# A change to a kernel

A Trainium2 kernel in raw Bass. Each change is traced through the code before it is run; then its result is given, and at the end why.

## The inputs

From the reference program:

~~~python
kernel_name = 'mk_gps_d1_gnn_r8_1d7ac7'
~~~

The reference program's inputs, by name, type and shape:

~~~text
x: float32 [6250, 256]
src: int32 [200000]
dst: int32 [200000]
L0_gnn_W: float32 [256, 256]
L0_gnn_att_src: float32 [4, 64]
L0_gnn_att_dst: float32 [4, 64]
L0_gnn_bias: float32 [256]
L0_mix_W_qkv: float32 [256, 384]
L0_mix_W_out: float32 [128, 256]
L0_mix_b_out: float32 [256]
L0_ffn_W_gat: float32 [256, 16]
L0_ffn_att_src: float32 [4, 4]
L0_ffn_att_dst: float32 [4, 4]
L0_ffn_b_gat: float32 [16]
L0_ffn_ln_gamma: float32 [16]
L0_ffn_ln_beta: float32 [16]
L0_ffn_W1: float32 [4, 256, 512]
L0_ffn_b1: float32 [4, 512]
L0_ffn_W2: float32 [4, 512, 256]
L0_ffn_b2: float32 [4, 256]
L0_ffn_edge_index: int32 [2, 131072]
~~~

## The kernel

This version passes the check below. Parts that the changes do not touch are left out, as marked.

~~~python
from contextlib import ExitStack
import concourse.bass as bass
from concourse import mybir
ALU = mybir.AluOpType
ACT = mybir.ActivationFunctionType
F32 = mybir.dt.float32
BF16 = mybir.dt.bfloat16
F32R = mybir.dt.float32r
I32 = mybir.dt.int32
U16 = mybir.dt.uint16
AX_X = mybir.AxisListType.X
RMAX = bass.bass_isa.ReduceOp.max
P = 128
N = 6250
D = 256
NB = 125
BLOCKS = N // NB
# ... lines 18 to 21 left out
GH, GC = 4, 64
EDGES = 200000
EP = 128
GT = 2
CH = 98
CHUNKS = 8
GROUPS = CH * CHUNKS
# ... lines 29 to 34 stand in the diff
STEPS = -(-PAIRS // (PG * SLOTS)) * SLOTS
LISTED = (STEPS + AHEAD) * PG
LH = LISTED // 2
EL = EP * GT
WHOLE_ROWS = EDGES // EL - (CHUNKS - 1) * CH
# ... lines 40 to 43 left out
MH, MD = 4, 32
MW = MH * MD
XH, XE = 4, 4
XF = XH * XE
XROW = XF + XH
XEDGES = 131072
XT = 4
XEP = XEDGES // P
CLASSES = 10
CB = BLOCKS // CLASSES
CN = CB * NB
XSTEPS = XEP // XT + CLASSES - 1
XRING = 5
# ... lines 57 to 61 left out
class Chain:
    def __init__(self, eng, sem, base=0):
        self.eng, self.sem, self.base, self.n = eng, sem, base, 0
    def also(self, ins):
        ins.then_inc(self.sem, 1)
        self.n += 1
    def link(self, ins):
        self.also(ins)
        self.eng.wait_ge(self.sem, self.base + self.n)
TURNS = (slice(0, 3 * P), slice(3 * P, 6 * P), slice(6 * P, 8 * P))
def sort_units():
# ... lines 73 to 75 left out
    rows = [("up", 1 << j) for j in reversed(range(whole))]
    turn = [("turn", n) for n in range(len(TURNS))]
# ... lines 78 to 81 left out
SORT = sort_units()
OPS = {"sign": 1, "mixed": 4, "up": 2, "turn": 1, "ends": 13, "list": 6, "decode": 12}
MOVES = {"mixed": 1, "up": 1}
SORT_DONE = [sum(OPS[kind] for kind, *_ in SORT[:n]) for n in range(len(SORT) + 1)]
SORT_ROOM = [sum(MOVES.get(kind, kind == "turn" and of == [2]) for kind, *of in SORT[:n]) % 2
             for n in range(len(SORT))]
SORT_OPS = SORT_DONE[-1]
# ... lines 89 to 91 left out
    V = nc.vector
# ... lines 93 to 97 left out
    V = nc.vector
    ch.also(V.tensor_tensor(y[:, :, 0, :], x[:, :, 0, :], x[:, :, 1, :], ALU.min))
    ch.also(V.tensor_tensor(y[:, :, 1, :], x[:, :, 0, :], x[:, :, 1, :], ALU.max))
def each_block(eng, step):
    SOME = 6
    trips = (BLOCKS - 4) // SOME
# ... lines 104 to 110 left out
def bcast(ap, axis, n):
    shape = list(ap.shape)
    shape.insert(axis, n)
    return ap.unsqueeze(axis).to_broadcast(shape)
def three_parts(nc, ch, x, parts):
    V = nc.vector
# ... lines 117 to 130 left out
    V = nc.vector
# ... lines 132 to 139 left out
def build(nc, x, src, dst, W, att_src, att_dst, gbias, W_qkv, W_out, b_out, W_gat, xatt_src, xatt_dst, b_gat,
# ... lines 141 to 146 left out
    with ExitStack() as whole:
        def scope(ctx):
            def sb(name, shape, dt=F32):
                return ctx.enter_context(nc.sbuf_tensor(name, shape, dt))
            def ps(name, shape):
                return ctx.enter_context(nc.psum_tensor(name, shape, F32))
            def sem(name):
                return ctx.enter_context(nc.semaphore(name))
            return sb, ps, sem
        sb, _, sem = scope(whole)
# ... lines 157 to 159 left out
        zeros = sb("zeros", [P, ROW])
# ... lines 161 to 175 left out
        with ExitStack() as first:
            fsb, _, _ = scope(first)
# ... lines 178 to 180 left out
            with ExitStack() as inner:
                isb, _, _ = scope(inner)
# ... lines 183 to 186 left out
                step_group, step_block = listed[0:1, 0:LISTED], listed[32:33]
# ... lines 188 to 209 left out
def tables(nc, scope, x, src, dst, W, att_src, att_dst, xedges, table, x_room, ident, ones, zeros, node, agg, sd_all,
# ... lines 211 to 216 left out
    with ExitStack() as ctx:
        sb, ps, _ = scope(ctx)
        def sem(name):
            used.append(nc.alloc_semaphore(name))
            return used[-1]
        rows = sb("rows", [CH, 2, CHUNKS, EL], I32)
# ... lines 223 to 260 left out
        XB = BLOCKS // XCH
# ... lines 262 to 273 left out
        chain = sem("tables_chain")
# ... lines 275 to 287 left out
        def _(sp):
# ... lines 289 to 308 left out
        def _(pool):
            G = nc.gpsimd
            loose = {"allow_small_or_imprecise_dtypes": True}
            G.memset(rows[:, 0, CHUNKS - 1, :], NOWHERE).then_inc(rows_cleared, 1)
            G.memset(rows[:, 1, CHUNKS - 1, :], 0).then_inc(rows_cleared, 1)
# ... lines 314 to 323 left out
            G.memset(zeros[:], 0.0).then_inc(others_set, 1)
            G.iota(node[:], [[1, NB]], base=0, channel_multiplier=0, **loose).then_inc(others_set, 1)
            G.iota(steps[:, 0:XSTEPS], [[1, XSTEPS]], base=0, channel_multiplier=0, **loose).then_inc(others_set, 1)
# ... lines 327 to 329 left out
        def _(dve):
            V = nc.vector
            ch = Chain(dve, chain)
            def measure(c):
                dve.wait_ge(x_loaded[c], 32)
                bs = slice(c * XB, (c + 1) * XB)
                for n in range(c * XB, (c + 1) * XB):
                    ch.also(V.bn_stats(stats[:, n, :], x_room[0:NB, n, :]))
                dve.wait_ge(chain, ch.n)
                mean_and_variance(nc, ch, stats[:, bs, :], mean[:, bs], rstd[:, bs])
                V.tensor_copy(stats[:, bs, 0], rstd[:, bs]).then_inc(var_ready, 1)
            def invert(c):
                bs = slice(c * XB, (c + 1) * XB)
# ... lines 343 to 352 left out
            V.tensor_scalar(rowsf[:, 0], rows[:, 0], 1.0, None, ALU.mult).then_inc(spread[0], 1)
            V.tensor_scalar(rowsf[:, 1], rows[:, 1], float(N - 1), None, ALU.min).then_inc(spread[1], 1)
            dve.wait_ge(spread[0], 1)
            V.tensor_reduce(ext[:, 0, :], rowsf[:, 0, :, :], AX_X, ALU.max).then_inc(largest, 1)
            ch.link(V.tensor_reduce(ext[:, 1, :], rowsf[:, 0, :, :], AX_X, ALU.min))
            dve.wait_ge(weights_in, 48)
            for n in range(2):
                ch.link(V.tensor_tensor(wprod, w_ext[:, :, 0:D], bcast(att[:, n, :], 1, KC), ALU.mult))
                V.reduce_sum(w_ext[:, :, D + n * GH:D + (n + 1) * GH], wprod.rearrange("p k (h c) -> p k h c", h=GH),
                             AX_X).then_inc(att_folded, 1)
# ... lines 363 to 425 left out
        def _(act):
# ... lines 427 to 446 left out
            def root(c):
                bs = slice(c * XB, (c + 1) * XB)
                act.wait_ge(var_ready, c + 1)
                nc.scalar.activation(rstd[:, bs], stats[:, bs, 0], ACT.Sqrt, bias=eps[:]).then_inc(std_ready, 1)
# ... lines 451 to 455 left out
            for n in range(BLOCKS):
# ... lines 457 to 462 left out
                nc.scalar.copy(sd_all[:, n, 0:2 * GH], psH[:, n % U, D:WIDE]).then_inc(h_kept, 1)
# ... lines 464 to 466 left out
        def _(pe):
# ... lines 468 to 479 left out
            def turn(n):
                pe.wait_ge(normed, n + 1)
                for c in range(KC):
                    last = nc.tensor.transpose(psT[:, n % U, c * NB:(c + 1) * NB], xn[:, n % XN, c * P:(c + 1) * P],
                                               ident[0:NB, 0:NB])
                last.then_inc(turned, 1)
# ... lines 486 to 510 left out
def edges(nc, scope, x, W_qkv, W_out, b_out, gbias, table, xmix, x_room, ident, ones, zeros, node, sd_all, ad_b,
          ex_self, topall, agg, src_i, dst_f, neg_base, step_group, step_block, sweeps, keys, spare, late,
          steps, signs, entries, cls_rel, xs_i, lo_all, hi_all, row):
    with ExitStack() as ctx:
        sb, ps, sem = scope(ctx)
        idx = sb("idx", [EP, SLOTS, ST], I32)
        rel = sb("rel", [EP, SLOTS, ST])
        msg = sb("msg", [EP, SLOTS, ST, ROW])
        hot = sb("hot", [EP, SLOTS, ST, NB])
        hotT = sb("hotT", [NB, 2, ST, EP], BF16)
# ... lines 521 to 527 left out
        kmaxs = sb("kmaxs", [MW, BLOCKS // 2])
# ... lines 529 to 532 left out
        context = sb("context", [MW, MW + 1])
# ... lines 534 to 541 left out
        ex_use = sb("ex_use", [NB, BLOCKS, GH])
        live = sb("live", [NB, 1])
        ext = [spare[:, 720 + n * 2:722 + n * 2] for n in range(3)]
        ext_i = spare[:, 726:728].bitcast(I32)
        step_of_row = steps[:, XSTEPS:]
        stepno = steps[:, 0:XSTEPS]
        below = spare[:, XEP - XSTEPS:].bitcast(BF16).rearrange("p (h k) -> p h k", h=2)
# ... lines 549 to 559 stand in the diff
        gathered = [[sem(f"gathered{u}_{j}") for j in range(ST)] for u in range(SLOTS)]
        assert BLOCKS * (STEPS // SLOTS) * 16 < 65536
        hot_ready = sem("hot_ready")
# ... lines 563 to 568 stand in the diff
        weighed = sem("weighed")
        summed = sem("summed")
        added = sem("added")
        chain = sem("edge_chain")
        moved = sem("moved")
# ... lines 574 to 580 left out
        part_taken = sem("part_taken")
        part_chain = sem("part_chain")
        sort_chain = sem("sort_chain")
# ... lines 584 to 586 left out
        ks_ready = sem("ks_ready")
        kx_ready = sem("kx_ready")
        xs_loaded = [sem(f"xs_loaded{h}") for h in range(2)]
        xin_loaded = [sem(f"xin_loaded{h}") for h in range(2)]
        xo_stored = [sem(f"xo_stored{h}") for h in range(2)]
# ... lines 592 to 599 stand in the diff
        TAKES = {"max": {1: 1, 3: 1, 5: 1}, "max_end": {1: 1, 3: 1, 4: 1}, "context": {1: 1, 2: 1, 4: 1, 5: 1},
                 "context_end": {0: MH, 1: 1, 2: 1, 3: 1, 4: 1}, "mix": {1: 2, 4: 2}, "none": {}}
        assert BLOCKS == 2 * (3 * 8 + 1) == 2 * 25 and TRIPS == 70
        FIRST_TAKE = {}
        taken = 0
        for name, _, trips in PARTS:
            FIRST_TAKE.setdefault(name, taken)
            taken += trips * sum(TAKES[name].values())
        ALL_TAKES = taken
        def takes_done(s, part, t, u):
            per = sum(TAKES[part].values())
            return s * ALL_TAKES + t * per + (FIRST_TAKE[part] + sum(c for w, c in TAKES[part].items() if w <= u))
        SORT_AT = {}
        for name, first_trip, trips in PARTS:
            for k in range(first_trip * SLOTS, (first_trip + trips) * SLOTS):
# ... lines 615 to 620 stand in the diff
        def count(eng):
            return eng.value_load(sweeps[0:1, 0:1], min_val=1, max_val=BLOCKS)
        @block.sync
        def _(sp):
            sp.dma_start(qkv[:], W_qkv.rearrange("(c p) n -> p c n", p=P)).then_inc(mix_loaded, 16)
# ... lines 626 to 643 left out
            with sp.Fori(0, n_sweeps) as s:
                for h in range(2):
                    load_turned(h, h)
                with sp.Fori(0, BLOCKS // 2 - 1) as t:
                    for h in range(2):
                        sp.wait_ge(part_taken, takes_done(s, "context", t, (1, 4)[h]))
                        load_turned(t * 2 + (2 + h), h)
                sp.wait_ge(part_taken, takes_done(s, "context", BLOCKS // 2 - 1, 4))
# ... lines 652 to 655 left out
                with sp.Fori(0, BLOCKS // 2 - 1) as t:
                    for h in range(2):
                        sp.wait_ge(part_taken, takes_done(s, "mix", t, (1, 4)[h]))
# ... lines 659 to 664 left out
                    sp.sem_inc(xo_free, 1)
                for h in range(2):
                    sp.wait_ge(part_taken, takes_done(s, "mix", BLOCKS // 2 - 1, (1, 4)[h]))
# ... lines 668 to 670 left out
                sp.sem_inc(xo_free, 1)
        @block.gpsimd
        def _(pool):
            nc.gpsimd.memset(v_t[:, MW:], 1.0).then_inc(mix_set, 1)
# ... lines 675 to 679 left out
            with pool.Fori(0, n_sweeps) as s:
                with pool.Fori(0, TRIPS) as i:
                    for u in range(SLOTS):
                        pool.wait_ge(staged, s * (STEPS + AHEAD) + i * SLOTS + (u + 1))
                        pool.sem_inc(opened, 1)
                        for j in range(ST):
                            nc.gpsimd.indirect_dma_start(
                                msg[:, u, j, :], None, table[:, :],
                                bass.IndirectOffsetOnAxis(ap=idx[:, u, j:j + 1], axis=0)).then_inc(gathered[u][j], 16)
        @block.scalar
        def _(act):
# ... lines 691 to 705 left out
            def step(s, part, first, t, u):
                k = t * SLOTS + (first * SLOTS + u)
                act.wait_ge(logits, s * STEPS + k + 1)
                nc.scalar.activation(w_p, lg[:, u, :, :], ACT.Exp).then_inc(weights, 1)
                nc.scalar.activation(msg[:, u, :, D:ROW], lg[:, u, :, :], ACT.Exp).then_inc(weights_kept, 1)
# ... lines 711 to 737 left out
        def _(dve):
            V = nc.vector
            V.tensor_copy(node_p, node[0:EP, :]).then_inc(node_kept, 1)
            dve.wait_ge(node_kept, 1)
            dve.sem_inc(moved, 1)
            ch = Chain(dve, shift_chain)
            ch.link(V.memset(live[:], 1.0))
            ch.link(V.tensor_tensor(s_self[:], as_all, ad_m[:, :, 0:GH], ALU.add))
            ch.link(V.scalar_tensor_tensor(s_self[:], s_self[:], SLOPE, s_self[:], ALU.mult, ALU.max))
            ch.link(V.tensor_tensor(s_top, ad_m[:, :, 0:GH], bcast(topall[:], 1, BLOCKS), ALU.add))
            ch.link(V.scalar_tensor_tensor(s_top, s_top, SLOPE, s_top, ALU.mult, ALU.max))
            ch.link(V.scalar_tensor_tensor(ad_m[:, :, GH:], s_self[:], SPREAD, s_top, ALU.add, ALU.min))
            V.tensor_tensor(s_self[:], s_self[:], ad_m[:, :, GH:], ALU.subtract).then_inc(self_shifted, 1)
            dve.wait_ge(self_shifted, 1)
            three_parts(nc, Chain(dve, shift_split), ad_m, ad_b)
# ... lines 753 to 777 stand in the diff
                done = takes_done(s, part, t, u)
                links = Chain(dve, part_chain, s * PART_LINKS)
                if part == "max":
                    take_max(t * 3 + u // 2).then_inc(part_taken, 1)
                if part == "max_end" and u == 1:
                    links.link(take_max(24))
                    dve.wait_ge(part_taken, done - 1)
                    links.link(V.tensor_reduce(peak[:], kmaxs[:], AX_X, ALU.max))
                    V.tensor_scalar(diag, ident[:], peak[:], -1.0, ALU.mult, ALU.mult).then_inc(part_taken, 1)
                links.n = 2
                if part == "max_end" and u == 3:
                    V.tensor_copy(nrow[:], part_of(NB, MW)).then_inc(part_taken, 1)
                if part == "max_end" and u == 4:
                    dve.wait_ge(part_taken, done - 1)
# ... lines 792 to 794 left out
                    V.tensor_copy(wqT, part_of(MW, D)).then_inc(part_taken, 1)
                if part == "context" and u % 3 == 1:
                    V.tensor_tensor(ks[:], part_of(NB, MW), nrow[:], ALU.add).then_inc(ks_ready, 1)
                    V.tensor_copy(v_t[:, 0:MW], part_of(NB, MW, MW)).then_inc(part_taken, 1)
                if part == "context" and u % 3 == 2:
                    dve.wait_ge(part_taken, done - 1)
                    V.tensor_tensor(context[:], context[:], part_of(MW, MW + 1), ALU.add).then_inc(part_taken, 1)
                links.n = 4
                if part == "context_end" and u == 0:
                    dve.wait_ge(part_taken, done - MH)
                    links.link(V.reciprocal(rk[:], context[:, MW:]))
                    for h in range(MH):
                        at = slice(h * MD, (h + 1) * MD)
                        V.tensor_scalar(cbd[at, at], context[at, at], rk[at, :], float(MD) ** -0.5, ALU.mult,
                                        ALU.mult).then_inc(part_taken, 1)
                if part == "context_end" and u == 1:
                    V.tensor_copy(cbdT, part_of(MW, MW)).then_inc(part_taken, 1)
                if part == "context_end" and u == 2:
                    V.tensor_copy(m_sb, part_of(MW, D)).then_inc(part_taken, 1)
                if part == "context_end" and u in (3, 4):
                    V.tensor_copy(meff[u - 3], part_of(P, D)).then_inc(part_taken, 1)
                if part == "mix":
                    h = u // 3
                    dve.wait_ge(xin_loaded[h], s * (32 * (BLOCKS // 2)) + t * 32 + 32)
# ... lines 819 to 825 stand in the diff
            def decode(s, ch, quarter):
                kept = keys[:].bitcast(U16).rearrange("c (h j p a) -> c p h j a", h=2, j=XT, a=2)
                of = slice(quarter * 32, (quarter + 1) * 32)
                cols = slice(quarter * 64, (quarter + 1) * 64)
                xd, q, t = [spare[:, n * 256:(n + 1) * 256] for n in range(3)]
                wide = "c (p h j) -> c p h j"
                def listed(tile):
                    return tile[:, cols, :].rearrange("c s j -> c (s j)")
                ch.link(V.tensor_copy(listed(xs_i).rearrange(wide, h=2, j=XT), kept[:, of, :, :, 0]))
# ... lines 835 to 838 left out
            def sort(s, ch, n):
                kind, *of = SORT[n]
                here, there = rooms(n)
                dve.wait_ge(sort_chain, s * SORT_OPS + SORT_DONE[n])
# ... lines 843 to 851 left out
                if kind == "turn":
                    cols = TURNS[of[0]]
# ... lines 854 to 862 left out
                if kind == "list":
                    at, cls = [spare[:, a * XSTEPS:(a + 1) * XSTEPS] for a in range(2)]
                    dve.wait_ge(xo_free, s * (BLOCKS // 2) + (BLOCKS // 2 + 1))
                    ch.link(V.tensor_scalar(at, part_of(P, XSTEPS), float(XEP // XT - 1), None, ALU.min))
                    ch.link(V.tensor_tensor(cls, stepno, at, ALU.subtract))
                    ch.link(V.tensor_scalar(cls, cls, float(CLASSES - 1), None, ALU.min))
                    ch.also(V.tensor_copy(entries[0:1], cls[0:1]))
                    ch.also(V.tensor_copy(entries[32:33], at[32:33]))
                    ch.link(V.tensor_scalar(cls_rel[:], cls, -float(CB), None, ALU.mult))
                if kind == "decode":
# ... lines 873 to 879 stand in the diff
                ch.link(V.reduce_sum(look[:], psD[:, 0:BESIDE].rearrange("p (j s f) -> p j f s", j=ST, s=3), AX_X))
                ch.link(V.tensor_tensor(lg[:, u, :, :], msg[:, u, :, D:ROW], look[:, :, 0:GH], ALU.add))
# ... lines 882 to 896 stand in the diff
                one_hot(2, s * (STEPS + AHEAD) + 3)
                sorting = Chain(dve, sort_chain, s * SORT_OPS)
                for part, first_trip, trips in PARTS:
                    for t in range(trips):
# ... lines 901 to 907 stand in the diff
                dve.wait_ge(hotT_ready, (s + 1) * (STEPS + 2))
                dve.wait_ge(added, (s + 1) * ((STEPS + 1) * PG) + 1)
                V.tensor_scalar(neg_base[:], neg_base[:], float(-NB), None, ALU.add).then_inc(moved, 1)
                V.tensor_scalar(step_block, step_block, 1, None, ALU.add).then_inc(moved, 1)
                V.memset(live[:], 0.0).then_inc(moved, 1)
                dve.wait_ge(moved, 3 * s + 4)
        @block.tensor
        def _(pe):
            pe.sem_inc(summed, AHEAD)
            pe.sem_inc(added, 1)
            pe.sem_inc(xo_free, 1)
# ... lines 919 to 923 left out
            def turn(u, done, free):
                pe.wait_ge(hot_ready, done)
                if free is not None:
                    pe.wait_ge(hotT_ready, free)
                for j in range(ST):
                    last = nc.tensor.transpose(psT[:, j * EP:(j + 1) * EP], hot[:, u, j, :],
                                               ident[0:EP, 0:EP])
                last.then_inc(hot_turned, 1)
            def blocks_of(at):
                return [pe.value_load(step_block[0:1, bass.ds(at * PG + (PG + n), 1)], min_val=0, max_val=BLOCKS - 1)
                        for n in range(PG)]
            def pick(bs, u, done):
                pe.wait_ge(hotT_ready, done)
                for j in range(ST):
# ... lines 938 to 946 stand in the diff
                                            x_room[:, bass.ds(pair * 2, 2), c * NB:(c + 1) * NB], start=c == 0,
                                            stop=c == KC - 1)
                return last
            def make(s, part, t, u):
                if part == "max" and u % 2 == 0:
                    return make_max(t * 3 + u // 2)
                if part == "max_end" and u == 0:
                    return make_max(24)
                if part == "max_end" and u == 2:
                    return nc.tensor.matmul(beside(NB, MW), ones[0:MW, 0:NB], diag, start=True, stop=True)
                if part == "max_end" and u == 3:
                    for c in range(KC):
                        last = nc.tensor.transpose(beside(MW, P, c * P), qkv[:, c, 0:MW], ident[:])
                    return last
                h = u // 3
                if part == "context" and u % 3 == 0:
                    pe.wait_ge(xs_loaded[h], s * (16 * BLOCKS) + t * 16 + 16)
                    for c in range(KC):
                        last = nc.tensor.matmul(beside(NB, 2 * MW), xs[:, h, c * NB:(c + 1) * NB], qkv[:, c, MW:],
                                                start=c == 0, stop=c == KC - 1)
                    return last
                if part == "context" and u % 3 == 1:
                    pe.wait_ge(kx_ready, s * BLOCKS + t * 2 + (u // 3 + 1))
                    return nc.tensor.matmul(beside(MW, MW + 1), kx[0:NB], v_t[:], start=True, stop=True)
                if part == "context_end" and u == 0:
                    return nc.tensor.transpose(beside(MW, MW), cbd, ident[:])
                if part == "context_end" and u == 1:
                    return nc.tensor.matmul(beside(MW, D), cbdT, wout[:], start=True, stop=True)
                if part == "context_end" and u in (2, 3):
                    return nc.tensor.matmul(beside(P, D), wqT[:, (u - 2) * P:(u - 1) * P], m_sb, start=True,
                                            stop=True)
                if part == "mix" and u % 3 == 0:
                    pe.wait_ge(xs_loaded[h], s * (16 * BLOCKS) + t * 16 + (16 * (BLOCKS // 2) + 16))
                    for c in range(KC):
                        nc.tensor.matmul(beside(NB, D), xs[:, h, c * NB:(c + 1) * NB], meff[c], start=c == 0,
                                         stop=False)
                    return nc.tensor.matmul(beside(NB, D), ones[0:1, 0:NB], bias[:, 0, :], start=False, stop=True)
                return None
            def make_sorted(s, n):
                kind, *of = SORT[n]
                if kind not in ("turn", "list"):
                    return None
                pe.wait_ge(sort_chain, s * SORT_OPS + SORT_DONE[n])
                if kind == "list":
                    for h in range(2):
                        last = nc.tensor.matmul(beside(P, XSTEPS), ones_b, below[:, h, :], start=h == 0, stop=h == 1)
                    return last
                here, _ = rooms(n)
                cols = TURNS[of[0]]
                for c in range(cols.start, cols.stop, P):
                    last = nc.tensor.transpose(beside(P, P, c - cols.start), here[:, c:c + P], ident[:])
                return last
# ... lines 999 to 1028 stand in the diff
                    for t in range(trips):
                        for u in range(SLOTS):
                            step(s, part, first, t, u)
def nodes(nc, scope, xmix, W_gat, xatt_src, xatt_dst, xtable, x_all, ident, agg, ex_self, xnT_all, hg_all, xad_all, row):
    U = 2
    XN = 20
    SOME = 5
# ... lines 1036 to 1038 left out
    with ExitStack() as ctx:
        sb, ps, sem = scope(ctx)
# ... lines 1041 to 1057 left out
        chain = sem("chain_n")
# ... lines 1059 to 1071 left out
        def _(sp):
# ... lines 1073 to 1088 left out
        def _(dve):
# ... lines 1090 to 1100 left out
            def measure(c):
                b = slice(c * HB, (c + 1) * HB)
                dve.wait_ge(chain, ch.n)
# ... lines 1104 to 1118 left out
            for c in range(CHN):
# ... lines 1120 to 1122 left out
                if c == 0:
                    dve.wait_ge(loaded, 48)
                    for n in range(2):
                        ch.link(V.tensor_tensor(wprod[:], wg[:, :, 0:XF], bcast(att[:, n, :], 1, KC), ALU.mult))
                        V.reduce_sum(wg[:, :, XF + n * XH:XF + (n + 1) * XH],
                                     wprod[:].rearrange("p k (h e) -> p k h e", h=XH), AX_X).then_inc(att_folded, 1)
# ... lines 1129 to 1133 left out
            V.tensor_reduce(top[:], hg_all[:, :, XF:].rearrange("p b h -> p h b"), AX_X, ALU.max).then_inc(top_known, 1)
# ... lines 1135 to 1141 left out
        def _(pool):
# ... lines 1143 to 1145 left out
        def _(act):
# ... lines 1147 to 1166 left out
        def _(pe):
            def turn(n):
                pe.wait_ge(normed, n + 1)
                for c in range(KC):
                    last = nc.tensor.transpose(psT[:, n % U, c * NB:(c + 1) * NB], xn[:, n % XN, c * P:(c + 1) * P],
                                               ident[0:NB, 0:NB])
                last.then_inc(turned, 1)
# ... lines 1174 to 1185 left out
def gating_sums_and_experts(nc, scope, xs_i, lo_all, hi_all, step_i, cls_i, cls_rel, xtable, xad_all, W1, b1, W2, b2, ident, zeros, node,
                            xnT, acc, y_dram, row):
    PAIR = 2
    PN = PAIR * NB
    SPAN = 10
    TRIPS = BLOCKS // PAIR
    TAIL = range(TRIPS * SPAN, XSTEPS)
    assert SPAN % XRING == 0 and SPAN % 2 == 0
    RING = [w % XRING for w in range(SPAN)]
    TURN = [w % 3 for w in range(SPAN - 1)] + [1]
    CF = CB * 2 * XH
    CR = CB * XROW
    with ExitStack() as ctx:
        sb, ps, sem = scope(ctx)
        idx = sb("xidx", [P, XRING, XT], I32)
        msg = sb("xmsg", [P, XRING, XT, XROW])
        lg = sb("xlg", [P, XRING, XT, XH])
        hot = sb("xhot", [P, XRING, XT, NB])
        hotT = sb("xhotT", [NB, 3, XT, P])
        hi = sb("xhi", [P, XT, CB])
        prod = sb("xprod", [P, XT, CB, 2 * XH])
        look = sb("xlook", [P, XT, 2 * XH])
        wide = sb("xwide", [P, 3, XT, CB, XROW])
        bid = sb("bid", [P, CB])
        b2f = hot[0:1].rearrange("p s j n -> p (s j n)")[:, 0:XE * D]
        w1 = sb("w1", [P, XE, KC, HID])
        w2 = sb("w2", [P, XE, HC, D])
        b1c = sb("b1c", [P, XE, HC])
        b2k = sb("b2k", [3, XE * D], BF16)
        ones3 = sb("ones3", [3, NB], BF16)
        hid = sb("hid", [P, 2, HC, PN])
        b2p = hid[0:1].rearrange("p s c n -> p (s c n)").bitcast(BF16)[:, 0:3 * XE * D] \
# ... lines 1218 to 1226 stand in the diff
        hi_p = psK[:, 256:256 + XT * CB].rearrange("p (j b) -> p j b", j=XT)
        iotas = sem("iotas_g")
        iotas_kept = sem("iotas_kept")
        chain = sem("chain_g")
        staged = sem("staged_g")
# ... lines 1232 to 1236 left out
        dst_picked = sem("dst_picked_g")
        picked_read = sem("picked_read_g")
        logits = sem("logits_g")
        weights = sem("weights_g")
        weighed = sem("weighed_g")
        widened = sem("widened")
        summed = sem("summed_g")
        added = sem("added_g")
# ... lines 1245 to 1264 left out
        def _(sp):
# ... lines 1266 to 1274 left out
            def store(q, u):
# ... lines 1276 to 1280 left out
                sp.sem_inc(y_free, 1)
# ... lines 1282 to 1286 left out
        def _(pool):
            nc.gpsimd.iota(bid[:], [[1, CB]], base=0, channel_multiplier=0,
                           allow_small_or_imprecise_dtypes=True).then_inc(iotas, 1)
            def gather(k, w):
                u = RING[w % SPAN]
                pool.wait_ge(staged, k + 1)
                pool.sem_inc(opened, 1)
                for j in range(XT):
                    nc.gpsimd.indirect_dma_start(
                        msg[:, u, j, :], None, xtable[:, :],
                        bass.IndirectOffsetOnAxis(ap=idx[:, u, j:j + 1], axis=0)).then_inc(gathered[u], 16)
# ... lines 1298 to 1303 left out
        def _(act):
            act.sem_inc(act_done, HC)
            act.sem_inc(y_free, 2)
            def stage(k, w):
                at = step_at(act, k)
# ... lines 1309 to 1314 left out
            def step(k, w):
                act.wait_ge(logits, k + 1)
                nc.scalar.activation(msg[:, RING[w], :, XF:], lg[:, RING[w], :, :], ACT.Exp).then_inc(weights, 1)
# ... lines 1318 to 1349 left out
        def _(dve):
# ... lines 1351 to 1353 left out
            V.tensor_copy(node_p, node[:]).then_inc(iotas_kept, 1)
# ... lines 1355 to 1357 left out
            ch = Chain(dve, b2_split)
# ... lines 1359 to 1361 left out
                ch.link(V.tensor_copy(b2p[:, n, :], b2f))
            dve.wait_ge(iotas_kept, 3)
            PER = 5
            def one_hot(k, w):
                at = step_at(dve, k)
# ... lines 1367 to 1378 stand in the diff
                at = step_at(dve, k)
                ch = Chain(dve, chain, PER * k)
                blk = bcast(hi_all[:, bass.ds(at, 1), :].rearrange("p a j -> p (a j)"), 2, CB)
                first_of = cls_rel[:, bass.ds(k, 1)]
                ch.also(V.scalar_tensor_tensor(hi[:], blk, first_of, bcast(bid_p, 1, XT), ALU.add, ALU.is_equal))
                if not first:
# ... lines 1385 to 1393 stand in the diff
                ch.link(V.tensor_tensor(l, msg[:, u, :, XF:], look[:, :, 0:XH], ALU.add))
                ch.link(V.scalar_tensor_tensor(l, l, SLOPE, l, ALU.mult, ALU.max))
                assert ch.n == PER
                V.tensor_tensor(l, l, look[:, :, XH:], ALU.subtract).then_inc(logits, 1)
                if exists(k, 3):
                    one_hot(*later(k, w, 3))
                dve.wait_ge(weights, k + 1)
                m = msg[:, u, :, 0:XF].rearrange("p j (h e) -> p j h e", h=XH)
                V.tensor_tensor(m, m, bcast(msg[:, u, :, XF:], 3, XE), ALU.mult).then_inc(weighed, 1)
                dve.wait_ge(weighed, k + 1)
                for j in range(XT):
                    done = V.tensor_tensor(wide[:, TURN[w % SPAN], j], bcast(hi_p[:, j, :], 2, XROW),
# ... lines 1406 to 1412 stand in the diff
            for w in range(1, SPAN):
                step(w, w, 0, False)
            with dve.Fori(1, TRIPS) as i:
                for w in range(SPAN):
# ... lines 1417 to 1426 stand in the diff
            def turn(k, w):
                pe.wait_ge(hot_ready, k + 1)
                if not (isinstance(k, int) and k == 0):
                    pe.wait_ge(hotT_ready, k)
                for j in range(XT):
                    last = nc.tensor.transpose(psT[:, j * P:(j + 1) * P], hot[:, RING[w], j, :], ident[:])
                last.then_inc(hot_turned, 1)
            def pick(k, w):
                c = pe.value_load(cls_i[:, bass.ds(k, 1)], min_val=0, max_val=CLASSES - 1)
                pe.wait_ge(hotT_ready, k + 1)
# ... lines 1437 to 1451 stand in the diff
            def first_products(i, e):
                pe.wait_ge(act_done, i * (XE * HC) + (e * HC + HC))
                for c in range(HC):
                    for kc in range(KC):
                        last = nc.tensor.matmul(psA[:, c, 0:PN], w1[:, e, kc, c * P:(c + 1) * P],
                                                xnT[:, bass.ds(i * PAIR, PAIR), kc * NB:(kc + 1) * NB],
# ... lines 1458 to 1471 left out
            turn(2, 2)
            pe.wait_ge(weights_loaded, 16 * LOADS)
            pe.wait_ge(b2_spread, 16 * 3)
            pe.wait_ge(ones3_set, 1)
            def step(k, w, i=None):
                if exists(k, 1):
                    pick(*later(k, w, 1))
                if i is not None and w % 2 == 0 and w < 2 * XE:
# ... lines 1480 to 1488 stand in the diff
            for w, k in enumerate(TAIL):
                step(k, w % SPAN)
def load_experts(sp, y_dram, y_sb, y_loaded, n, u):
    for p in HALVES:
        sp.dma_start(y_sb[p, u], y_dram[bass.ds(n * XE + 1, XE), p].rearrange("e p f -> p e f")) \
            .then_inc(y_loaded[u], 16)
def gates(nc, scope, b_gat, gamma, beta, hg_all, xad_all, acc, gate, row, y_dram, y_sb, y_loaded):
    with ExitStack() as ctx:
        sb, _, sem = scope(ctx)
# ... lines 1498 to 1509 left out
        chain = sem("chain_h")
# ... lines 1511 to 1514 left out
        def _(sp):
# ... lines 1516 to 1520 left out
        def _(act):
# ... lines 1522 to 1528 left out
        def _(dve):
# ... lines 1530 to 1581 left out
def combine(nc, scope, x_all, gate, y_dram, y_sb, y_loaded, out):
    PAIR = 2
    TRIPS = BLOCKS // PAIR // YSLOTS
    PER = XE * PAIR
    with ExitStack() as ctx:
        _, _, sem = scope(ctx)
        added = sem("y_added")
# ... lines 1589 to 1591 left out
        def _(sp):
            with sp.Fori(1, TRIPS) as i:
                for u in range(YSLOTS):
                    n = i * YSLOTS + u
                    sp.wait_ge(added, (n - (YSLOTS - 1)) * PER)
                    load_experts(sp, y_dram, y_sb, y_loaded, n, u)
        @block.vector
        def _(dve):
            def add(n, u, trip):
                dve.wait_ge(y_loaded[u], trip * 32 + 32)
                for e in range(XE):
                    for h in range(PAIR):
                        xb = x_all[:, bass.ds(n * PAIR + h, 1), :].rearrange("p a d -> p (a d)")
                        g = gate[:, bass.ds(n * PAIR + h, 1), e:e + 1].rearrange("p a d -> p (a d)")
                        if e > 0:
                            dve.wait_ge(added, n * PER + ((e - 1) * PAIR + h + 1))
                        nc.vector.scalar_tensor_tensor(xb, y_sb[:, u, e, h * D:(h + 1) * D], g, xb, ALU.mult, ALU.add) \
                            .then_inc(added, 1)
# ... lines 1610 to 1615 left out
        def _(act):
            ov = out.rearrange("(b p) d -> p b d", p=NB)
            with act.Fori(0, BLOCKS // PAIR) as i:
                act.wait_ge(added, i * PER + PER)
# ... lines 1620 to 1627 left out
def kernel(**inputs):
# ... lines 1629 to 1634 left out
    for name in _INS:
        a = _np.ascontiguousarray(inputs[name])
        arrays[f"in_{name}"] = a
        args.append(nc.dram_tensor(f"in_{name}", a.shape, _mybir.dt.from_np(a.dtype), kind="ExternalInput").ap())
# ... lines 1639 to 1642 left out
~~~

## The check

Each version is built for the chip and then run in the instruction-level simulator with its race detector on. The run must end, and the outputs must be finite and agree with the reference within bounds. A version can fail by a data race, a semaphore race, a deadlock, NaN or inf, wrong values, a read of memory that it has not written, or a refusal by the build. The simulator fills memory that was never written with NaN and refuses most reads of bytes that still belong to an earlier tile.

## Change 1, to the kernel above

~~~diff
--- before.py
+++ after.py
@@ -29,6 +29,7 @@
 ROW = D + GH
 SLOTS = 6
 AHEAD = 4
+SUMS = 3
 PAIRS = GROUPS + BLOCKS - 1
 PG = 2
 ST = PG * GT
@@ -549,11 +550,12 @@
         ones_b = late[:, 4 * MW + 4 * D:4 * MW + 4 * D + P // 2].bitcast(BF16)
         psT = ps("psT_e", [NB, 512])
         psD = ps("psD_e", [EP, 512])
+        psM = ps("psM_e", [P, 512])
         psN = ps("psN_e", [EP, 512])
+        node_p = psN[:, 0:NB]
         psW = ps("psW_e", [EP, 512])
-        node_p = psN[:, 0:NB]
         w_p = psW[:, 0:ST * GH].rearrange("p (j h) -> p j h", j=ST)
-        psS = ps("psS_e", [NB, 2, PG, 512])
+        psS = ps("psS_e", [NB, SUMS, 512])
         as_all, ad_m = sd_all[:, :, 0:GH], sd_all[:, :, GH:]
         staged = sem("staged")
         opened = sem("opened")
@@ -563,6 +565,7 @@
         hot_turned = sem("hot_turned")
         hotT_ready = sem("hotT_ready")
         dst_picked = sem("dst_picked")
+        made = sem("made")
         logits = sem("logits")
         weights = sem("weights")
         weights_kept = sem("weights_kept")
@@ -592,8 +595,10 @@
         xo_free = sem("xo_free")
         block = ctx.enter_context(nc.Block())
         TRIPS = STEPS // SLOTS
+        assert STEPS * PG % SUMS == 0
         PICK = 3 * 2 * GH
         BESIDE = ST * PICK
+        LINKS = 4
         assert TRIPS * SLOTS == STEPS
         PARTS = (("max", 0, 8), ("max_end", 8, 1), ("context", 9, 25), ("context_end", 34, 1), ("mix", 35, 25),
                  ("none", 60, 10))
@@ -615,6 +620,13 @@
                 if k >= SLOTS and k % SLOTS not in TAKES[name] and len(SORT_AT) < len(SORT):
                     SORT_AT[k] = len(SORT_AT)
         assert len(SORT_AT) == len(SORT), (len(SORT_AT), len(SORT))
+        MAKES = {"max": (0, 2, 4), "max_end": (0, 2, 3), "context": (0, 1, 3, 4), "context_end": (0, 1, 2, 3),
+                 "mix": (0, 3), "none": ()}
+        MADE = [0]
+        for name, _, trips in PARTS:
+            for k in range(len(MADE) - 1, len(MADE) - 1 + trips * SLOTS):
+                sorted_next = k + 1 in SORT_AT and SORT[SORT_AT[k + 1]][0] in ("turn", "list")
+                MADE.append(MADE[-1] + (sorted_next or k % SLOTS in MAKES[name]))
         def rooms(n):
             pair = (keys[:], xs_i[:].rearrange("p s j -> p (s j)").bitcast(F32))
             return pair[SORT_ROOM[n]], pair[1 - SORT_ROOM[n]]
@@ -753,25 +765,25 @@
             dve.wait_ge(mix_loaded, 64)
             V.tensor_tensor(bias[:, 0, :], bias[:, 0, :], bias[:, 1, :], ALU.add).then_inc(mix_set, 1)
             n_sweeps = count(dve)
-            PER = 4
             def one_hot(u, done):
                 dve.wait_ge(staged, done)
                 V.tensor_tensor(hot[:, u, :, :], bcast(node_p, 1, ST), bcast(rel[:, u, :], 2, NB),
                                 ALU.is_equal).then_inc(hot_ready, 1)
-            def add(at, bank, s):
-                bs = [dve.value_load(step_block[0:1, bass.ds(at * PG + n, 1)], min_val=0, max_val=BLOCKS - 1)
-                      for n in range(PG)]
+            def added_to(at):
+                return [dve.value_load(step_block[0:1, bass.ds(at * PG + n, 1)], min_val=0, max_val=BLOCKS - 1)
+                        for n in range(PG)]
+            def add(at, bs, s):
                 dve.wait_ge(summed, s * (STEPS + 1) + at + (1 + AHEAD))
                 for n, b in enumerate(bs):
                     to = agg[:, bass.ds(b, 1), :]
                     dve.wait_ge(added, s * ((STEPS + 1) * PG) + at * PG + (n + 1))
-                    V.tensor_tensor(to, to, psS[:, bank, n, 0:ROW].rearrange("p (a r) -> p a r", a=1),
+                    V.tensor_tensor(to, to, psS[:, ((at - 1) * PG + n) % SUMS, 0:ROW].rearrange("p (a r) -> p a r", a=1),
                                     ALU.add).then_inc(added, 1)
             def part_of(rows, cols, at=0):
-                return psD[0:rows, BESIDE + at:BESIDE + at + cols]
+                return psM[0:rows, at:at + cols]
             PART_LINKS = 2 + 2 + 1
             def take_max(t):
-                return V.tensor_reduce(kmaxs[:, bass.ds(t, 1)], part_of(MW, 2 * NB), AX_X, ALU.max)
+                return V.tensor_reduce(kmaxs[:, t:t + 1], part_of(MW, 2 * NB), AX_X, ALU.max)
             def take(s, part, t, u, k):
                 if u not in TAKES[part]:
                     return
@@ -819,7 +831,7 @@
                     dve.wait_ge(xo_free, s * (BLOCKS // 2) + t + 1)
                     V.tensor_tensor(xo[:, h, :], part_of(NB, D), xin[:, h, :], ALU.add).then_inc(part_taken, 1)
                     dve.wait_ge(self_ready, s * BLOCKS + t * 2 + (h + 1))
-                    dve.wait_ge(added, s * ((STEPS + 1) * PG) + k * PG + 1)
+                    dve.wait_ge(added, s * ((STEPS + 1) * PG) + k * PG + (PG + 1))
                     to = agg[:, t * 2 + h, 0:D]
                     V.tensor_tensor(to, to, hin[:, h, :], ALU.add).then_inc(part_taken, 1)
                     dve.wait_ge(part_taken, done)
@@ -873,7 +885,7 @@
                     decode(s, ch, *of)
             def step(s, part, first_trip, t, u, sorting):
                 k = t * SLOTS + (first_trip * SLOTS + u)
-                ch = Chain(dve, chain, s * (PER * STEPS) + k * PER)
+                ch = Chain(dve, chain, s * (LINKS * STEPS) + k * LINKS)
                 for j in range(ST):
                     dve.wait_ge(gathered[u][j], s * (TRIPS * 16) + t * 16 + (first_trip + 1) * 16)
                 dve.wait_ge(dst_picked, s * (STEPS + 1) + k + 1)
@@ -882,15 +894,18 @@
                 ch.link(V.scalar_tensor_tensor(lg[:, u, :, :], lg[:, u, :, :], SLOPE, lg[:, u, :, :], ALU.mult, ALU.max))
                 ch.link(V.scalar_tensor_tensor(lg[:, u, :, :], look[:, :, GH:], 80.0, lg[:, u, :, :], ALU.add, ALU.min))
                 V.tensor_tensor(lg[:, u, :, :], lg[:, u, :, :], look[:, :, GH:], ALU.subtract).then_inc(logits, 1)
-                assert ch.n == PER
+                assert ch.n == LINKS
                 one_hot((u + 3) % SLOTS, s * (STEPS + AHEAD) + k + 4)
+                bs = added_to(k)
+                dve.wait_ge(weights, s * STEPS + k + 1)
+                m = msg[:, u, :, 0:D].rearrange("p j (h c) -> p j h c", h=GH)
+                V.tensor_tensor(m, m, bcast(w_p, 3, GC), ALU.mult).then_inc(weighed, 1)
+                add(k, bs, s)
+                if k > 0 and MADE[k] > MADE[k - 1]:
+                    dve.wait_ge(made, s * MADE[-1] + MADE[k])
                 take(s, part, t, u, k)
                 if k in SORT_AT:
                     sort(s, sorting, SORT_AT[k])
-                dve.wait_ge(weights, s * STEPS + k + 1)
-                m = msg[:, u, :, 0:D].rearrange("p j (h c) -> p j h c", h=GH)
-                V.tensor_tensor(m, m, bcast(w_p, 3, GC), ALU.mult).then_inc(weighed, 1)
-                add(k, (u + 1) % 2, s)
             with dve.Fori(0, n_sweeps) as s:
                 one_hot(0, s * (STEPS + AHEAD) + 1)
                 one_hot(1, s * (STEPS + AHEAD) + 2)
@@ -901,7 +916,7 @@
                         for u in range(SLOTS):
                             step(s, part, first_trip, t, u, sorting)
                 assert sorting.n == SORT_OPS, sorting.n
-                add(STEPS, (STEPS + 1) % 2, s)
+                add(STEPS, added_to(STEPS), s)
                 dve.wait_ge(staged, (s + 1) * (STEPS + AHEAD))
                 dve.wait_ge(dst_picked, (s + 1) * (STEPS + 1))
                 dve.wait_ge(hot_turned, (s + 1) * (STEPS + 3))
@@ -938,9 +953,9 @@
                     last = nc.tensor.matmul(psD[:, j * PICK:(j + 1) * PICK], hotT[:, u % 2, j, :],
                                             ad_b[:, bass.ds(bs[j // GT], 1)].rearrange("p a s f -> p (a s f)"),
                                             start=True, stop=True)
-                return last
+                last.then_inc(dst_picked, 1)
             def beside(rows, cols, at=0):
-                return psD[0:rows, BESIDE + at:BESIDE + at + cols]
+                return psM[0:rows, at:at + cols]
             def make_max(pair):
                 for c in range(KC):
                     last = nc.tensor.matmul(beside(MW, 2 * NB), qkv[:, c, MW:2 * MW],
@@ -999,30 +1014,30 @@
             def step(s, part, first, t, u):
                 k = t * SLOTS + (first * SLOTS + u)
                 bs = blocks_of(k + 1)
-                pe.wait_ge(logits, s * STEPS + k + 1)
-                if u in TAKES[part]:
-                    pe.wait_ge(part_taken, takes_done(s, part, t, u))
-                if k in SORT_AT and SORT[SORT_AT[k]][0] in ("turn", "list"):
-                    pe.wait_ge(sort_chain, s * SORT_OPS + SORT_DONE[SORT_AT[k] + 1])
-                picked = pick(bs, u + 1, s * (STEPS + 2) + k + 2)
-                made = make_sorted(s, SORT_AT[k + 1]) if k + 1 in SORT_AT else make(s, part, t, u)
-                (made or picked).then_inc(dst_picked, 1)
-                pe.wait_ge(added, s * ((STEPS + 1) * PG) + k * PG + 1)
+                pe.wait_ge(chain, s * (LINKS * STEPS) + k * LINKS + 1)
+                pick(bs, u + 1, s * (STEPS + 2) + k + 2)
+                turn((u + 3) % SLOTS, s * (STEPS + 3) + k + 4, s * (STEPS + 2) + k + 3)
                 pe.wait_ge(weighed, s * STEPS + k + 1)
                 pe.wait_ge(weights_kept, s * STEPS + k + 1)
                 for j in range(ST):
-                    last = nc.tensor.matmul(psS[:, u % 2, j // GT, 0:ROW], hot[:, u, j, :], msg[:, u, j, :],
+                    if j % GT == 0:
+                        pe.wait_ge(added, s * ((STEPS + 1) * PG) + k * PG + (j // GT + 1))
+                    last = nc.tensor.matmul(psS[:, (k * PG + j // GT) % SUMS, 0:ROW], hot[:, u, j, :], msg[:, u, j, :],
                                             start=j % GT == 0, stop=j % GT == GT - 1)
                 last.then_inc(summed, 1)
-                turn((u + 3) % SLOTS, s * (STEPS + 3) + k + 4, s * (STEPS + 2) + k + 3)
+                if MADE[k + 1] > MADE[k]:
+                    if u in TAKES[part]:
+                        pe.wait_ge(part_taken, takes_done(s, part, t, u))
+                    sorts = make_sorted(s, SORT_AT[k + 1]) if k + 1 in SORT_AT else None
+                    (sorts or make(s, part, t, u)).then_inc(made, 1)
             with pe.Fori(0, n_sweeps) as s:
                 turn(0, s * (STEPS + 3) + 1, None)
                 turn(1, s * (STEPS + 3) + 2, s * (STEPS + 2) + 1)
-                pick(blocks_of(0), 0, s * (STEPS + 2) + 1).then_inc(dst_picked, 1)
+                pick(blocks_of(0), 0, s * (STEPS + 2) + 1)
                 turn(2, s * (STEPS + 3) + 3, s * (STEPS + 2) + 2)
                 pe.wait_ge(added, s * ((STEPS + 1) * PG) + 1)
                 for n in range(PG):
-                    last = nc.tensor.matmul(psS[:, 1, n, 0:ROW], zeros[:, 0:NB], zeros[:, 0:ROW], start=True,
+                    last = nc.tensor.matmul(psS[:, (n - PG) % SUMS, 0:ROW], zeros[:, 0:NB], zeros[:, 0:ROW], start=True,
                                             stop=True)
                 last.then_inc(summed, 1)
                 for part, first, trips in PARTS:
@@ -1218,9 +1233,9 @@
             .rearrange("p (s n) -> p s n", s=3)
         y_room = sb("y_room", [NB, 2, PAIR, D])
         psT = ps("psT_g", [NB, 512])
-        psD = ps("psD_g", [P, 512])
+        psD = ps("psD_g", [P, 2, 512])
         psK = ps("psK", [P, 512])
-        psS = ps("psS_g", [NB, 2, 512])
+        psS = ps("psS_g", [NB, 512])
         psA = ps("psA", [P, HC, 256])
         psY = ps("psY", [NB, PAIR, D])
         node_p, bid_p = psK[:, 0:NB], psK[:, 128:128 + CB]
@@ -1367,12 +1382,12 @@
                 V.tensor_tensor(hot[:, RING[w], :, :], bcast(node_p, 1, XT),
                                 bcast(lo_all[:, bass.ds(at, 1), :].rearrange("p a j -> p (a j)"), 2, NB),
                                 ALU.is_equal).then_inc(hot_ready, 1)
-            def add(k, bank):
+            def add(k):
                 c = dve.value_load(cls_i[:, bass.ds(k, 1)], min_val=0, max_val=CLASSES - 1)
                 dve.wait_ge(summed, k + 1)
                 to = acc[:, bass.ds(c * CB, CB), :]
                 dve.wait_ge(added, k + 2)
-                V.tensor_tensor(to, to, psS[:, bank, 0:CR].rearrange("p (b r) -> p b r", b=CB), ALU.add) \
+                V.tensor_tensor(to, to, psS[:, 0:CR].rearrange("p (b r) -> p b r", b=CB), ALU.add) \
                     .then_inc(added, 1)
             def step(k, w, visit, first):
                 u = RING[w % SPAN]
@@ -1385,9 +1400,9 @@
                     dve.wait_ge(widened, k)
                 ch.link(V.scalar_tensor_tensor(hi_p, blk, first_of, bcast(bid_p, 1, XT), ALU.add, ALU.is_equal))
                 dve.wait_ge(dst_picked, k + 1)
-                V.tensor_tensor(prod[:], psD[:, 0:XT * CF].rearrange("p (j b f) -> p j b f", j=XT, b=CB),
+                V.tensor_tensor(prod[:], psD[:, w % 2, 0:XT * CF].rearrange("p (j b f) -> p j b f", j=XT, b=CB),
                                 bcast(hi[:], 3, 2 * XH), ALU.mult).then_inc(picked_read, 1)
-                dve.wait_ge(picked_read, k + 1)
+                dve.wait_ge(picked_read, k + 2)
                 ch.link(V.reduce_sum(look[:], prod[:].rearrange("p j b f -> p j f b"), AX_X))
                 dve.wait_ge(gathered[u], (visit * RING.count(u) + (w // XRING + 1)) * (16 * XT))
                 l = lg[:, u, :, :]
@@ -1406,7 +1421,7 @@
                                            bcast(msg[:, u, j, :], 1, CB), ALU.mult)
                 done.then_inc(widened, 1)
                 if not first:
-                    add(k - 1, (w - 1) % 2)
+                    add(k - 1)
             for a in range(3):
                 one_hot(a, a)
             step(0, 0, 0, True)
@@ -1417,10 +1432,11 @@
                     step(i * SPAN + w, w, i, False)
             for w, k in enumerate(TAIL):
                 step(k, w, TRIPS, False)
-            add(XSTEPS - 1, (len(TAIL) - 1) % 2)
+            add(XSTEPS - 1)
         @block.tensor
         def _(pe):
             pe.sem_inc(added, 2)
+            pe.sem_inc(picked_read, 1)
             for h in range(PAIR):
                 last = nc.tensor.matmul(psY[:, h, :], zeros[:, 0:NB], zeros[:, 0:D], start=True, stop=True)
             last.then_inc(y_ready, 1)
@@ -1437,15 +1453,15 @@
                 if not (isinstance(k, int) and k == 0):
                     pe.wait_ge(picked_read, k)
                 for j in range(XT):
-                    last = nc.tensor.matmul(psD[:, j * CF:(j + 1) * CF], hotT[:, TURN[w], j, :],
+                    last = nc.tensor.matmul(psD[:, w % 2, j * CF:(j + 1) * CF], hotT[:, TURN[w], j, :],
                                             xad_all[:, bass.ds(c * CB, CB), :].rearrange("p b f -> p (b f)"),
                                             start=True, stop=True)
                 last.then_inc(dst_picked, 1)
             def sums(k, w):
                 pe.wait_ge(widened, k + 1)
-                pe.wait_ge(added, k + 1)
+                pe.wait_ge(added, k + 2)
                 for j in range(XT):
-                    last = nc.tensor.matmul(psS[:, w % 2, 0:CR], hot[:, RING[w], j, :],
+                    last = nc.tensor.matmul(psS[:, 0:CR], hot[:, RING[w], j, :],
                                             wide[:, TURN[w], j].rearrange("p b r -> p (b r)"),
                                             start=j == 0, stop=j == XT - 1)
                 last.then_inc(summed, 1)
@@ -1480,9 +1496,9 @@
                     first_products(i, w // 2)
                 if i is not None and w % 2 == 1 and w >= 3:
                     second_products(i, (w - 3) // 2)
-                sums(k, w)
                 if exists(k, 3):
                     turn(*later(k, w, 3))
+                sums(k, w)
             with pe.Fori(0, TRIPS) as i:
                 for w in range(SPAN):
                     step(i * SPAN + w, w, i)
~~~

### Trace

1. Diff inventory.
- Constant `SUMS = 3` is added.
- Edges PSUM: `psM` is new (1 bank), `psS` becomes `[NB, SUMS, 512]`, and `node_p` stays on `psN`.
- New semaphore `made`, assert `STEPS * PG % SUMS == 0`, `LINKS = 4` in place of `PER`, and the lists `MAKES` and `MADE`.
- DVE helpers: `added_to`, `add` on bank `((at - 1) * PG + n) % SUMS`, `part_of` on `psM`, and `t:t + 1` in `take_max`.
- The mix take's `added` wait grows by `PG`.
- DVE step: weighing and `add` move ahead of `take` and `sort`, and a `made` wait sits between them.
- PE: `pick` increments `dst_picked`, and `beside` is on `psM`.
- PE step is reordered: it waits on `chain`, then runs pick, turn, sums, and the make last. The unconditional `part_taken` wait and the `sort_chain` wait for the current step go away.
- Gating: `psD` gets 2 banks, `psS` gets 1, `picked_read` starts at 1, `added` waits shift, and `turn` precedes `sums`.

2. Space. Edges before: psT, psD, psN, psW plus 2·2 for psS is 8 banks. After: psT, psD, psM, psN, psW plus 3 is 8 banks. Gating trades one psS bank for one psD bank, so the total is unchanged. The width of `part_of` and `beside` shrinks nothing: 2·MW = 256 and 2·NB = 250 fit in 512 columns.

3. Could the three-bank sum ring overwrite an unread sum? `added` starts at 1, and `add(at)` raises it to 2·at+3. At step k, n=0 writes bank 2k mod 3, whose earlier tenant is position 2k−3, that is step k−2, n=1. `add(k-1)` reads that tenant, ending at 2k+1, and PE waits for k·2+1. For n=1 the tenant is position 2k−2, read by `add(k)` n=0, which gives 2k+2, and PE waits for exactly that. k=0: the zeros lie in banks 1 and 2, bank 0 is free at 1, and bank 1 waits for 2. k=1: banks 2 and 0 wait for 3 and 4. k=419: positions 838 and 839 are banks 1 and 2. TRIPS is 70, so STEPS is 420 and 840 mod 3 = 0; the next sweep's zeros wait for 842·s+1. No overlap, in bytes or in banks.

4. Does `add` wait for enough? `add(k)` asks for `summed` ≥ k+5; 4 initial, 1 for the zeros and k sums give k+5. Satisfied exactly when the sums of step k−1 finish.

5. Can `pick(k+1)` overwrite `psD` while DVE reads it? PE waits `chain` ≥ 4k+1. The first link of DVE step k is `reduce_sum(look, psD...)`, the only visible psD reader; the later links use `look` and `lg`. `LINKS` is 4, and the assert checks the chain's count. That read is ordered.

6. Does the earlier `turn(k+3)` deadlock or clobber `hotT`? It needs `hot_ready` k+4, from DVE step k's `one_hot`, which comes before any wait on PE step k's sums. `hotT` slot (k+3) mod 2 is shared with k+1, and `pick(k+1)` is still ahead of `turn(k+3)` on PE; the Trainium skill's TensorE page says matmuls start and complete in program order, so `hot_turned` covers that read. The copy itself is in lines left out, untouched by the diff.

7. `made` counts. PE increments it once for each step k with `MADE[k+1] > MADE[k]`; DVE step k waits for `MADE[k]`, reached by PE at the end of step k−1. At that point PE needs the take of step k−1 only, so there is no cycle. At k=0, `MADE[0]` is 0 and nothing is awaited.

8. Who protects `psM` from the next make? For a take at u in `TAKES`, PE waits `part_taken` when it makes at that u. Context u=1: the take reads psM, then PE waits `takes_done(..., 1)` and writes. Context u=3: the last read is the take at u=2, issued before DVE's weighing of u=3, which PE awaited. Takes hold.

9. The same question for sorts. `SORT_AT` places units only at steps with `k % SLOTS not in TAKES[name]`: in "max" u = 0, 2, 4; in "context" u = 0, 3; in "mix" u = 0, 2, 3, 5. `MAKES` has "max" 0, 2, 4; "context" 0, 3; "mix" 0, 3. So a sort step in max or context is always also a make step, and at least half the sort steps of mix are.

10. Follow a "turn" unit n at step k, context u=3. At the end of step k−1 (u=2), `sorted_next` is true; PE runs `make_sorted`, which transposes into `beside(P, P, ...)` in psM and increments `made`. DVE step k runs weighing, `add(k)`, waits `made`, then `sort`, which consumes psM. The body of the turn (854 to 862) is left out, but "list" visibly reads `part_of(P, XSTEPS)`, and the transposes of a turn have no other use than being read from psM.

11. PE step k now: the waits are `chain` 4k+1, `hotT_ready`, `hot_ready`, `hotT_ready`, `weighed` k+1, `weights_kept`, and `added` up to 2k+2. Each DVE increment among these precedes `sort` in DVE step k. Then `MADE[k + 1] > MADE[k]` holds, because 3 is in `MAKES["context"]`. `u in TAKES` is false for 3. k+1 is u=4, a take step, so `sorts` is None. `make` waits `xs_loaded`, about a DMA, and its matmuls write `beside(NB, 2 * MW)`: columns 0 to 255 of psM, the bytes that the sort is to read.

12. Does any other line order them? The old step had `pe.wait_ge(sort_chain, s * SORT_OPS + SORT_DONE[SORT_AT[k] + 1])`, which covered this; it is removed. `make_sorted` waits `sort_chain`, but only when k+1 is itself a turn or list. In max, `make_max` shows no wait before its matmul; in mix u=0 or 3 the wait is `xs_loaded` again. The old order also kept `sort` before weighing; now weighing and both increments of `add` precede it, so those waits cover nothing.

13. Do turns fall on such steps? Sort units fill, in order, 21 max steps, 3 in max_end, 50 context steps and 1 in context_end, then mix and none. Every one in max and context is a make step. The list of units is partly left out, but it has three turns for each transposition; for all turns and the list to avoid make steps, they would have to fall only on max_end u=5, context_end u=5, mix u=2 and 5, or none. The alternation of turns with row and partition merges makes that implausible.

14. Gating. `pick(k)` waits `picked_read` ≥ k; with 1 initial, that is the product of k−2, the former tenant of bank k mod 2 (SPAN is even). DVE waits k+2 for its own product. `sums(k)` waits `added` k+2, reached by `add(k-1)`; DVE reaches it in step k after `summed` k, given by PE's previous step. No cycle.

15. Forecast. The sum ring, psD and gating rotations close. The unordered pair is PE's make into psM against DVE's sort of the same step reading psM: one bank, overlapping bytes, with the reader after every increment PE waits for. The PSUM page calls simultaneous use of one bank and quadrant a collision, and the detector should report it ahead of any wrong sort order. The forecast is a data race.

Verdict before the run: it fails with a data race (chance of passing: 6 in 100).

### Result

The version failed with a data race.

~~~text
PsumBankConflict: PSUM bank conflict (core 0): DVE READ(psM_e) and the earlier PE WRITE(psM_e) both use PSUM bank 2, partitions 0-31, and nothing orders them: the earlier instruction is PE instruction #2272 and engine DVE is only synchronized with PE instructions through #2258.
Prior Instruction I-47760 :  PE Matmult out=[dt.float32@psM_e_set:[[512, 125], [1, 256]]] in=[dt.float32@qkv_set+512:[[768, 128], [1, 256]], dt.float32@xs_set+375:[[500, 128], [1, 125]]] start_tensor_calc=False stop_tensor_calc=True tile_size=(128, 128) tile_position=(0, 0)  update:S[made]++1
Current Instruction I-16505 : DVE TensorCopy wait:S[sort_chain]>=R[DVE_tmp_16502] out=[dt.float32@keys_set:[[1024, 128], [1, 384]]] in=[dt.float32@psM_e_set:[[512, 128], [1, 384]]]  update:S[sort_chain]++1
  F
~~~

## Trying a fix

Steps 11 and 12 found this. The earlier write, PE #2272, is the `make` of context u=3 (`xs` offset 375 means h=1), incrementing `made`; DVE's 384-column `TensorCopy` is a turn's read, updating `sort_chain`. The make needs the removed wait for that turn's end.

~~~diff
--- before.py
+++ after.py
@@ -1029,4 +1029,6 @@
                     if u in TAKES[part]:
                         pe.wait_ge(part_taken, takes_done(s, part, t, u))
+                    if k in SORT_AT and SORT[SORT_AT[k]][0] in ("turn", "list"):
+                        pe.wait_ge(sort_chain, s * SORT_OPS + SORT_DONE[SORT_AT[k] + 1])
                     sorts = make_sorted(s, SORT_AT[k + 1]) if k + 1 in SORT_AT else None
                     (sorts or make(s, part, t, u)).then_inc(made, 1)
~~~

Every make now follows the turn or list of its own step; where a step makes nothing, the next step's `weighed` follows that read on DVE. No cycle arises: DVE's sort at k needs only `made` through `MADE[k]`, which PE gave at step k-1, and `summed` for `add(k)`. Counts and banks are unchanged. The gating rotation comes later and has not yet been run, so a second fault could still be hidden there. Chance of passing: 85 in 100.

The patched version passed the check.

The run confirms the cure: the wait puts each make after its own step's turn or list. It gives up only the overlap that raced. Steps without a make keep the wait dropped. The gating rotation passed along with it, but no run tested it alone, and the patched version was not run on a chip. "DVE's sort at k needs only" is false: `sort` also waits for `sort_chain`, and a list for `xo_free`. The absence of a cycle still stands: the patched version ran to the end.

## Why change 1 failed

Two engines that touch one PSUM bank and quadrant need an order between them; the rule comes from the message and the Trainium skill's PSUM page. Before the change, `pe.wait_ge(sort_chain, ... SORT_DONE[SORT_AT[k] + 1])` gave it. On a chip, unordered accesses can collide, which that page gives as error 1004 and wrong reads, and the data could also be overwritten (not run).

The trace in hindsight. Steps 10 to 12 decided it: a "turn" at context u = 3, the make into the same columns, and the removed wait.

Step 1, "The unconditional `part_taken` wait": false; it stood under `if u in TAKES[part]` and survives inside the `made` condition.

Step 7, "PE needs the take of step k−1 only": false; `make_sorted` also waits for `sort_chain` at `SORT_DONE[n]`, and `make` for `kx_ready` or `xs_loaded`. Those counts come from earlier work or a load, so the absence of a cycle stands, and the patched version ran to the end.

Step 9, `MAKES` has "context" 0, 3: incomplete; the entry is `(0, 1, 3, 4)`. The conclusion for context stands, because the sort steps of context are only u = 0 and 3.

Steps 10 and 13 leaned on the left-out body of "turn" and list of sort units; the message showed such a read at a make step.

To carry over. When a result's consumer is moved later on one engine, or another engine's wait for it is dropped, check that every next access by another engine to that PSUM bank and quadrant is still ordered after the consumer, by one wait or by a chain of them, including steps where a different kind of work used the bank.
